# A change to a kernel

A Trainium2 kernel in raw Bass. Each change is traced through the code before it is run; then its result is given, and at the end why.

## The inputs

From the reference program:

~~~python
kernel_name = 'mk_conv_preact_d2_conv_nchw256_f6e5a5'
~~~

The reference program's inputs, by name, type and shape:

~~~text
x: float32 [1, 256, 96, 96]
L0_conv_Wq: float32 [256, 256]
L0_conv_bq: float32 [256]
L0_conv_Wk: float32 [256, 256]
L0_conv_bk: float32 [256]
L0_conv_Wv: float32 [256, 256]
L0_conv_bv: float32 [256]
L1_conv_Wc: float32 [256, 256]
L1_conv_bc: float32 [256]
L1_conv_Woff: float32 [4, 2, 256]
L1_conv_boff: float32 [4, 2]
L1_conv_Wwt: float32 [4, 256]
L1_conv_bwt: float32 [4]
~~~

## The kernel

This version passes the check below. Parts that the changes do not touch are left out, as marked.

~~~python
import itertools
from contextlib import ExitStack
import numpy as np
import concourse.bass as bass
from concourse import mybir
F32 = mybir.dt.float32
BF16 = mybir.dt.bfloat16
F32R = mybir.dt.float32r
U32 = mybir.dt.uint32
ALU = mybir.AluOpType
ACT = mybir.ActivationFunctionType
AX_X = mybir.AxisListType.X
ds = bass.ds
P = 128
C, H, W = 256, 96, 96
HW = H * W
CB = C // P
NT = HW // P
GROUPS = 32
PER_GROUP = C // GROUPS
EPS = 1e-5
HEADS = 4
NFLOW = 3 * HEADS
NPROJ = C + NFLOW
LEVELS = 255.0
ROUND = 1.5 * 2.0 ** 23
CHUNK = 512
NCH = HW // CHUNK
QCH = 768
NQ = HW // QCH
QT = QCH // P
CUT = int(0.05 * (H // 2))
SPLITS = 3
ROWS = 32
STACK = SPLITS * ROWS
BLOCKS = 8
THIRD = HW // 3
THIRD_TILES = THIRD // P
def bf16_bits(a):
    u = np.ascontiguousarray(a, np.float32).view(np.uint32).astype(np.uint64)
    return ((u + 0x7FFF + ((u >> 16) & 1)) >> 16).astype(np.uint16)
def from_bits(b):
    return (b.astype(np.uint32) << 16).view(np.float32)
def split3(a):
    out = []
    for _ in range(SPLITS):
        out.append(bf16_bits(a.astype(np.float32)))
        a = a - from_bits(out[-1])
    return out
def high_bits(a):
    u = a.astype(np.float32).view(np.uint32).astype(np.uint64)
    return (((u + 0x7FF + ((u >> 12) & 1)) >> 12) << 12).astype(np.uint32).view(np.float32)
def shape_constants():
# ... lines 54 to 58 left out
    def phase(ab):
        return 2 * np.pi * ((ab[0] * yy + ab[1] * xx) % W) / W
# ... lines 61 to 96 left out
def build(nc, x, WqT, bq, WvT, bv, WpT, bp, out):
# ... lines 98 to 101 left out
    table = nc.dram_tensor("table", (HW + W, 2 * C), F32, kind="Internal").ap()
    with ExitStack() as ctx:
        def sb(name, shape, dt=F32):
            return ctx.enter_context(nc.sbuf_tensor(name, shape, dt))
        def sem(name):
            return ctx.enter_context(nc.semaphore(name))
        ps = ctx.enter_context(nc.psum_tensor("ps", [P, 8, CHUNK], F32))
# ... lines 109 to 116 left out
        def link(eng, ins):
            linked[0] += 1
            ins.then_inc(link_sem, 1)
            eng.wait_ge(link_sem, linked[0])
        def mark(ins):
            linked[0] += 1
            ins.then_inc(link_sem, 1)
            return linked[0]
        col = {}
        def column(name, n=1):
            if name not in col:
                col[name] = (sum(w for _, w in col.values()), n)
            a, w = col[name]
            return small[:, a:a + w]
# ... lines 131 to 138 left out
        with ExitStack() as c0:
            def sb0(name, shape, dt=F32):
                return c0.enter_context(nc.sbuf_tensor(name, shape, dt))
            v = sb0("v", [P, CB, HW])
            pick_mask = sb0("pick_mask", [P, (3 * C + CHUNK) // 2])
            pick = pick_mask[:, 0:3 * C // 2].bitcast(BF16).rearrange("p (t c) -> p t c", t=3)
            mask = pick_mask[:, 3 * C // 2:].bitcast(BF16)
            wq = sb0("wq", [P, CB, C])
            wvs = sb0("wvs", [P, CB, C])
            bqs = sb0("bqs", [P, C], BF16)
            ones = sb0("ones", [P, P], BF16)
            with ExitStack() as c1:
                def sb1(name, shape, dt=F32):
                    return c1.enter_context(nc.sbuf_tensor(name, shape, dt))
                ana = sb1("ana", [P, NT, P], BF16)
                wv = sb1("wv", [P, CB, C])
                stats = sb1("stats", [P, CB, NCH, 6])
                mxs = sb1("mxs", [P, CB, NQ])
                mns = sb1("mns", [P, CB, NQ])
                a_ring = [sb1(f"a_ring{i}", [P, QCH]) for i in range(2)]
                t_ring = [sb1(f"t_ring{i}", [P, QCH]) for i in range(2)]
                u_ring = [sb1(f"u_ring{i}", [P, QCH], BF16) for i in range(2)]
                bq_parts = sb1("bq_parts", [3, 3 * P])
                bq3 = sb1("bq3", [3, C])
                bq_rest, bq_sum, bq_row = (t_ring[1][0:3, i * C:(i + 1) * C] for i in range(3))
                bqp = [bq_parts[:, i * P:(i + 1) * P].bitcast(BF16) for i in range(3)]
                qt_ring = [sb1(f"qt_ring{i}", [P, QT, P], BF16) for i in range(2)]
                PIECES = 6
                x_landed = [[sem(f"x_landed{t}{i}") for i in range(PIECES)] for t in range(CB)]
                w_landed = sem("w_landed")
                ana_landed = sem("ana_landed")
                c_landed = sem("c_landed")
                bq_landed = sem("bq_landed")
                stats_done = sem("stats_done")
                mean_in = sem("mean_in")
# ... lines 174 to 183 left out
                abs_free = sem("abs_free")
                minmax_done = sem("minmax_done")
# ... lines 186 to 188 left out
                u_ready = sem("u_ready")
# ... lines 190 to 195 left out
                def q_psum(slot):
                    return ps[:, 2 * slot, 0:QCH // 2].bitcast(BF16)
                PRE_CHUNKS = NQ
                PRE = CB * PRE_CHUNKS
                FOURS = NQ // 4
                assert NCH - PRE_CHUNKS == CB * FOURS
                with nc.Block(no_gpsimd_drain=True) as block:
                    @block.sync
                    def _(sp):
                        n = HW // PIECES
                        for t in range(CB):
                            for i in range(PIECES):
                                sp.dma_start(xs[:, t, i * n:(i + 1) * n], x_c[t][:, i * n:(i + 1) * n]) \
                                    .then_inc(x_landed[t][i], 16)
                                if t == 0 and i == 0:
                                    sp.dma_start(group[:, :], k_["group"]).then_inc(c_landed, 16)
                                    sp.dma_start(ident[:, :], k_["ident"]).then_inc(c_landed, 16)
                        sp.dma_start(wv[:, :, :], WvT.rearrange("(t p) n -> p t n", p=P)).then_inc(w_landed, 16)
                        sp.dma_start(column("bvp"), bv).then_inc(w_landed, 16)
                        sp.dma_start(ana[:, :, :], k_["ana"].bitcast(BF16)).then_inc(ana_landed, 16)
                        sp.dma_start(identb[:, :], k_["identb"].bitcast(BF16)).then_inc(bq_landed, 16)
                        sp.dma_start(wq[:, :, :], WqT.rearrange("(t p) n -> p t n", p=P)).then_inc(bq_landed, 16)
                        sp.dma_start(wp[:, :, :], WpT.rearrange("(t p) n -> p t n", p=P)).then_inc(bq_landed, 16)
                        sp.dma_start(pick, k_["pick"].bitcast(BF16)).then_inc(bq_landed, 16)
                        for r in range(3):
                            sp.dma_start(bq3[r:r + 1, :], bq.rearrange("(a n) -> a n", a=1)).then_inc(bq_landed, 16)
                        sp.dma_start(column("eye3")[0:3, :], k_["ident"][0:3, 0:3]).then_inc(bq_landed, 16)
                        sp.wait_ge(bq_landed, 16 * 8)
                        sp.wait_ge(ana_landed, 16)
                    @block.vector
                    def _(dve):
                        V = nc.vector
                        V.memset(column("one"), 1.0).then_inc(cst_ready, 1)
                        V.memset(column("eps"), EPS).then_inc(cst_ready, 1)
                        V.memset(ones[:, :], 1.0).then_inc(cst_ready, 1)
                        V.memset(bqs[:, :], 0.0).then_inc(cst_ready, 1)
                        V.memset(mask, 0.0).then_inc(cst_ready, 1)
                        per = NCH // PIECES
                        for t in range(CB):
                            for i in range(PIECES):
                                dve.wait_ge(x_landed[t][i], 16)
                                for j in range(i * per, (i + 1) * per):
                                    V.bn_stats(stats[:, t, j, :], xs[:, t, j * CHUNK:(j + 1) * CHUNK]).then_inc(stats_done, 1)
                        dve.wait_ge(stats_done, NCH * CB)
                        for t in range(CB):
                            V.bn_aggr(column("mv")[:, 2 * t:2 * t + 2],
                                      stats[:, t, :, :].rearrange("p a b -> p (a b)")).then_inc(mean_in, 1)
                        dve.wait_ge(mean_in, CB)
                        dve.wait_ge(mean_out, 1)
                        mv = column("mv").rearrange("p (t k) -> p k t", k=2)
                        link(dve, V.tensor_copy(column("mg"), ps[:, 7, 0:2]))
                        link(dve, V.tensor_tensor(column("d"), mv[:, 0, :], column("mg"), ALU.subtract))
                        link(dve, V.tensor_tensor(column("mean"), column("d"), column("d"), ALU.mult))
                        V.tensor_tensor(column("e"), column("mean"), mv[:, 1, :], ALU.add).then_inc(var_in, 1)
                        dve.wait_ge(var_out, 1)
                        V.tensor_scalar(column("var"), ps[:, 7, 2:4], EPS, None, ALU.add).then_inc(std_in, 1)
                        dve.wait_ge(std_out, 1)
                        link(dve, V.reciprocal(column("rstd"), column("std")))
                        V.scalar_tensor_tensor(column("nmr"), column("mg"), -1.0, column("rstd"), ALU.mult, ALU.mult) \
                            .then_inc(norm_ready, 1)
                        dve.wait_ge(w_landed, 32)
                        for t in range(CB):
                            V.tensor_scalar(wvs[:, t, :], wv[:, t, :], column("rstd")[:, t:t + 1], None,
                                            ALU.mult).then_inc(wvs_ready, 1)
                        dve.wait_ge(norm_ready, 1)
                        dve.wait_ge(bvp_out, 1)
                        V.tensor_tensor(column("bvp"), column("bvp"), ps[:, 7, 4:6], ALU.add).then_inc(bvp_ready, 1)
                        for t in range(CB):
                            with dve.Fori(0, NQ // 2) as j:
                                for u in range(2):
                                    dve.wait_ge(abs_ready, j * 2 + (t * NQ + u + 1))
                                    V.tensor_reduce(mxs[:, t, ds(j * 2 + u, 1)], a_ring[u][:, :], AX_X, ALU.max) \
                                        .then_inc(minmax_done, 1)
                                    V.tensor_reduce(mns[:, t, ds(j * 2 + u, 1)], a_ring[u][:, :], AX_X, ALU.min) \
                                        .then_inc(abs_free, 1)
                            dve.wait_ge(minmax_done, NQ * (t + 1))
                            dve.wait_ge(abs_free, NQ * (t + 1))
                            one = slice(t, t + 1)
                            link(dve, V.tensor_reduce(column("mx_")[:, one], mxs[:, t, :], AX_X, ALU.max))
                            link(dve, V.tensor_reduce(column("mn")[:, one], mns[:, t, :], AX_X, ALU.min))
                            link(dve, V.tensor_tensor(column("ptp")[:, one], column("mx_")[:, one], column("mn")[:, one],
                                                      ALU.subtract))
                            link(dve, V.reciprocal(column("rp")[:, one], column("ptp")[:, one]))
                            link(dve, V.tensor_scalar(column("sc")[:, one], column("rp")[:, one],
                                                      LEVELS * (1 + 2.0 ** -22), None, ALU.mult))
                            link(dve, V.scalar_tensor_tensor(column("less_mn")[:, one], column("ptp")[:, one],
                                                             -(0.5 - 2.0 ** -16) / (LEVELS * (1 + 2.0 ** -22)),
                                                             column("mn")[:, one], ALU.mult, ALU.subtract))
                            dve.sem_inc(scale_ready, 1)
                        dve.sem_inc(u_ready, 2)
                        def rounded(n, u):
                            dve.wait_ge(abs_free, n + (CB * NQ + 1))
                            dve.wait_ge(transposed, n + 1)
                            V.tensor_scalar(u_ring[u][:, :], t_ring[u][:, :], ROUND, -ROUND,
                                            ALU.add, ALU.add).then_inc(u_ready, 1)
                        def q_out(n, u):
                            dve.wait_ge(transposed, n + 3)
                            dve.wait_ge(qt_free, n + 1)
                            V.tensor_copy(qt_ring[u][:, :, :].rearrange("p a b -> p (a b)"), q_psum(u)).then_inc(qt_ready, 1)
                        rounded(0, 0)
                        rounded(1, 1)
                        with dve.Fori(1, CB * NQ // 2) as j:
                            for u in range(2):
                                q_out(j * 2 + (u - 2), u)
                                rounded(j * 2 + u, u)
                        for u in range(2):
                            q_out(CB * NQ - 2 + u, u)
                    @block.gpsimd
                    def _(pool):
                        G = nc.gpsimd
                        done = [0]
                        def chain(ins):
                            done[0] += 1
                            ins.then_inc(bias_step, 1)
                            pool.wait_ge(bias_step, done[0])
                        pool.wait_ge(bq_landed, 16 * 8)
                        pool.wait_ge(cst_ready, 5)
                        chain(G.tensor_copy(bqp[0], bq3[:, :]))
                        chain(G.tensor_tensor(bq_rest, bq3[:, :], bqp[0], ALU.subtract))
                        chain(G.tensor_copy(bqp[1], bq_rest))
                        chain(G.tensor_tensor(bq_rest, bq_rest, bqp[1], ALU.subtract))
                        chain(G.tensor_copy(bqp[2], bq_rest))
                        for i in range(3):
                            o = bq_row if i else bq_sum
                            chain(G.tensor_scalar(o, bqp[i], column("eye3")[0:3, i:i + 1], 0.0, ALU.mult, ALU.add))
                            if i:
                                chain(G.tensor_tensor(bq_sum if i == 1 else bqs[0:3, :], bq_sum, bq_row, ALU.add))
                        for t in range(CB):
                            chain(G.tensor_scalar(wp[:, t, C:C + 2 * HEADS], wp[:, t, C:C + 2 * HEADS], W / (W - 1.0), 0.0, ALU.mult, ALU.add))
                        for t in range(CB):
                            pool.wait_ge(scale_ready, t + 1)
                            with pool.Fori(0, NQ // 2) as j:
                                for u in range(2):
                                    n = j * 2 + (t * NQ + u)
                                    pool.wait_ge(abs_ready, n + (CB * NQ + 1))
                                    pool.wait_ge(u_ready, n + 1)
                                    pool.sem_inc(a_seen, 1)
                                    nc.gpsimd.tensor_scalar(t_ring[u][:, :], a_ring[u][:, :], column("less_mn")[:, t:t + 1],
                                                            column("sc")[:, t:t + 1], ALU.add, ALU.mult).then_inc(abs_free, 1)
                    @block.scalar
                    def _(act):
                        S = nc.scalar
                        act.wait_ge(std_in, 1)
                        S.activation(column("std"), column("var"), ACT.Sqrt).then_inc(std_out, 1)
                        def absolute(t, j, u):
                            S.activation(a_ring[u][:, :], xs[:, t, ds(j * (2 * QCH) + u * QCH, QCH)], ACT.Abs,
                                         scale=column("rstd")[:, t:t + 1], bias=column("nmr")[:, t:t + 1]).then_inc(abs_ready, 1)
                        def v_out(n, chunk, ob, slot):
                            act.wait_ge(v_psum, n + 1)
                            S.activation(v[:, ob, ds(chunk * CHUNK, CHUNK)], ps[:, 4 + slot, :], ACT.Identity,
                                         bias=column("bvp")[:, ob:ob + 1]).then_inc(v_free, 1)
                        half = NQ // 2
                        act.wait_ge(norm_ready, 1)
                        absolute(0, 0, 0)
                        absolute(0, 0, 1)
                        act.wait_ge(bvp_ready, 1)
                        for t in range(CB):
                            with act.Fori(0, half - 1) as j:
                                for u in range(2):
                                    n = j * 2 + (t * NQ + u)
                                    act.wait_ge(abs_free, n + 1)
                                    absolute(t, j + 1, u)
                                    v_out(n, j + t * half, u, u)
                            for u in range(2):
                                n = (t + 1) * NQ - 2 + u
                                act.wait_ge(abs_free, n + 1)
                                absolute((t + 1) % CB, 0, u)
                                v_out(n, n // 2, u, u)
                        def two_steps(t, pair):
                            nxt = (t, pair + 1) if pair + 1 < half else (t + 1, 0)
                            for u in range(2):
                                act.wait_ge(abs_free, t * NQ + 2 * pair + u + CB * NQ + 1)
                                absolute(nxt[0], nxt[1], u)
                        for i in range(CB * FOURS):
                            t, j = i // FOURS, i % FOURS
                            two_steps(t, 2 * j)
                            if i > 0:
                                v_out(PRE + i - 1, PRE_CHUNKS + i - 1, 0, 0)
                            if i < CB * FOURS - 1:
                                two_steps(t, 2 * j + 1)
                        v_out(PRE + CB * FOURS - 1, NCH - 1, 0, 0)
                    @block.tensor
                    def _(pe):
                        T = nc.tensor
                        pe.wait_ge(c_landed, 32)
                        pe.wait_ge(mean_in, CB)
                        T.matmul(ps[:, 7, 0:2], group[:, :], column("mv").rearrange("p (t k) -> p k t", k=2)[:, 0, :],
# ... lines 383 to 396 left out
                        def v_unit(n, chunk, ob):
                            pe.wait_ge(v_free, n + 1)
                            for kb in range(CB):
                                m = T.matmul(ps[:, 4 + ob, :], wvs[:, kb, ob * P:(ob + 1) * P],
                                             xs[:, kb, ds(chunk * CHUNK, CHUNK)], start=kb == 0, stop=kb == CB - 1)
                            m.then_inc(v_psum, 1)
# ... lines 403 to 406 left out
                        def turn(n, u):
                            pe.wait_ge(u_ready, n + 3)
                            for i in range(QT):
                                m = T.transpose(q_psum(u)[:, i * P:(i + 1) * P], u_ring[u][:, i * P:(i + 1) * P], identb[:, :])
                            m.then_inc(transposed, 1)
                        def v_quarter(n, chunk, i):
                            if i == 0:
                                pe.wait_ge(v_free, n + 2)
                            h, kb = i // 2, i % 2
                            m = T.matmul(ps[:, 4, h * (CHUNK // 2):(h + 1) * (CHUNK // 2)], wvs[:, kb, 0:P],
                                         xs[:, kb, ds(chunk * CHUNK + h * (CHUNK // 2), CHUNK // 2)], start=kb == 0, stop=kb == 1)
                            if i == 3:
                                m.then_inc(v_psum, 1)
# ... lines 420 to 432 left out
                        def coef_psum(t):
                            return ps[:, 6, t * P:(t + 1) * P]
                        def nothing(t, start):
                            T.matmul(coef_psum(t), mask[:, 0:P], mask[:, 0:P], start=start, stop=not start, skip_group_check=True)
# ... lines 437 to 446 left out
            with ExitStack() as c3:
                SLOTS = 3
# ... lines 449 to 456 left out
                ROUNDS = NCH // 3
                TPC = CHUNK // P
                LAG = 4
                def chunk_of(n):
                    return n % 3 * ROUNDS + n // 3
                def columns(n):
                    return slice(chunk_of(n) * CHUNK, (chunk_of(n) + 1) * CHUNK)
                with ExitStack() as c2:
                    def sb2(name, shape, dt=F32):
                        return c2.enter_context(nc.sbuf_tensor(name, shape, dt))
# ... lines 467 to 502 left out
                EARLY_V = [(12, 5), (13, 7)]
                STEP_V = [(14, 6), (15, 7), (16, 6), (17, 7)]
                LATE_V = EARLY_V + STEP_V
                def late_v_of(n):
                    return max(0, chunk_of(n) - LATE_V[0][0] + 1)
                def spread_banks(n):
                    return (6, 7) if n < NCH - LAG else ((0, 1), (2, 3), (4, 5), (0, 1))[n - (NCH - LAG)]
                def sb3(name, shape, dt=F32):
                    return c3.enter_context(nc.sbuf_tensor(name, shape, dt))
                QUAD = 4 * C
                FLOWS = slice(C, C + 2 * HEADS)
                HEADS_COLS = slice(C, NPROJ)
                SKIP = float(2 ** 20)
                PAIRS = NT // 2
                ON_DVE = [[(k, q) for k in range(HEADS) for q in range(n[k])] for n in ((3, 3, 2, 2), (3, 2, 2, 2))]
                ON_PE = [[(k, q) for k in range(HEADS) for q in range(4) if (k, q) not in mine] for mine in ON_DVE]
                ND = [len(mine) for mine in ON_DVE]
                NP = [len(mine) for mine in ON_PE]
                HALF = 5
                TURNS = []
# ... lines 523 to 527 left out
                PLACE = {a: i for i, a in enumerate(itertools.chain(*TURNS))}
                SIZES = [1, 3, 8] + [12] * 5
                MOST = max(SIZES)
                FIRST = [sum(SIZES[:g]) for g in range(len(SIZES))]
                assert sum(SIZES) == NT
                GROUP_OF = [g for g, n in enumerate(SIZES) for _ in range(n)]
                UP_FRONT = 3
                FLOWS_AHEAD = 20
# ... lines 536 to 554 left out
                DIAGS = 4
                assert max(NP) < 8
                MORE = 4
# ... lines 558 to 561 left out
                DONE_PAIRS = QUAD // (2 * P)
                DONE_GROUPS = PAIRS // DONE_PAIRS
                places += [xs[:, cb, i * QUAD:(i + 1) * QUAD] for i in range(DONE_GROUPS) for cb in range(CB)]
                FIRST_DONE = len(places) - DONE_GROUPS * CB
                JOINS = [2 * DONE_PAIRS * i + 22 for i in range(DONE_GROUPS)]
# ... lines 567 to 618 left out
                PE_SUM, DVE_SUM, TURNED, PROJECT = (0, 1), 2, (3, 4), (5, 6)
                LAST = PAIRS - 1
                LAST_TURNED, LAST_PROJECT = (TURNED[LAST % 2], PE_SUM[0]), (PROJECT[LAST % 2], 7)
                def flow_bank(g):
                    return (1, 4, 5)[g] if g < UP_FRONT else 7
                def added_by(t, n):
                    return PLACE[t, n] + 1
                def last_of_head(t, k):
                    return max(n for n, (head, _) in enumerate(ON_DVE[t % 2]) if head == k)
                def diags_by(t):
                    return (t // 2) * sum(NP) + sum(NP[:t % 2 + 1])
                with nc.Block(no_gpsimd_drain=True) as block:
                    @block.sync
                    def _(sp):
                        sp.dma_start(sel[:, :, :], k_["sel"]).then_inc(sel_landed, 16)
                        sp.dma_start(bias_row[:, :], bp.rearrange("(a n) -> a n", a=1).broadcast_to([P, NPROJ])).then_inc(grid_landed, 16)
                        sp.dma_start(grid[:, :, :], k_["grid"]).then_inc(grid_landed, 16)
                        sp.wait_ge(zeros_ready, 1)
                        sp.dma_start(table[0:W, 0:C], zeros).then_inc(edges_stored, 16)
                        sp.dma_start(table[HW:HW + W, C:2 * C], zeros).then_inc(edges_stored, 16)
                        def store(n):
                            u = n % SLOTS
                            for h in range(2):
                                sp.wait_ge(stage_ready, 2 * n + h + 1)
                                r = chunk_of(n) * CHUNK + h * 2 * P
                                sp.dma_start(table[r + W:r + W + 2 * P, 0:C].rearrange("(a p) c -> p a c", p=P),
                                             stage[u][h]).then_inc(stored[u], 16)
                                sp.dma_start(table[r:r + 2 * P, C:2 * C].rearrange("(a p) c -> p a c", p=P),
                                             stage[u][h]).then_inc(stored[u], 16)
                        for n in range(NCH):
                            store(n)
                        for p in range(LAST):
                            sp.wait_ge(out_ready, p + 1)
                            sp.dma_start(out_c[:, :, p * 2 * P:(p + 1) * 2 * P], xs[:, :, p * 2 * P:(p + 1) * 2 * P]) \
                                .then_inc(written[p // DONE_PAIRS], 16)
                        for i in range(2):
                            sp.wait_ge(out_ready, LAST + 1 + i)
                            here = slice((NT - 2 + i) * P, (NT - 1 + i) * P)
                            sp.dma_start(out_c[:, :, here], xs[:, :, here]).then_inc(written[LAST // DONE_PAIRS], 16)
                        for i in range(DONE_GROUPS):
                            sp.wait_ge(written[i], 16 * (DONE_PAIRS + (i == LAST // DONE_PAIRS)))
                    @block.gpsimd
                    def _(pool):
                        def synthesis(n):
                            nc.gpsimd.dma_start(syn_ring[n % 2][:, :], k_["syn"][:, columns(n)]).then_inc(syn_landed[n % 2], 16)
                        synthesis(0)
                        synthesis(1)
                        nc.gpsimd.memset(zeros, 0.0).then_inc(zeros_ready, 1)
                        pool.wait_ge(grid_landed, 32)
                        nc.gpsimd.tensor_scalar(bias_row[:, FLOWS], bias_row[:, FLOWS], W / (W - 1.0), 0.0, ALU.mult, ALU.add) \
                            .then_inc(bias_row_ready, 1)
                        pool.wait_ge(bias_row_ready, 1)
                        nc.gpsimd.tensor_tensor(grid[:, :, :], grid[:, :, :],
                                                bias_row[:, None, HEADS_COLS].broadcast_to([P, NT, NFLOW]), ALU.add) \
                            .then_inc(grid_ready, 1)
                        for n in range(NCH + LAG):
                            if n + 2 < NCH:
                                pool.wait_ge(parts_ready, 2 * n + 2)
                                synthesis(n + 2)
                            if n < LAG:
                                continue
                            pool.wait_ge(y_ready, n - LAG + 1)
                            here = columns(n - LAG)
                            for cb in range(CB):
                                nc.gpsimd.tensor_tensor(xs[:, cb, here], xs[:, cb, here], v[:, cb, here], ALU.add) \
                                    .then_inc(x1_ready, 1)
                        nc.gpsimd.memset(more[:, :, :], 0.0).then_inc(more_filled, 1)
                        for u in range(len(stored)):
                            pool.wait_ge(stored[u], 64 * (NCH // len(stored)))
                        pool.wait_ge(edges_stored, 32)
                        pool.wait_ge(more_filled, 1)
                        for t in range(NT):
                            if t in FIRST:
                                pool.wait_ge(index_ready, GROUP_OF[t] + 1)
                            for k in range(HEADS):
                                a = place_of[t, k]
                                if earlier[t, k]:
                                    pool.wait_ge(added, added_by(earlier[t, k][0], last_of_head(*earlier[t, k])))
                                    pool.wait_ge(combined, earlier[t, k][0] + 1)
                                elif a >= FIRST_DONE:
                                    pool.wait_ge(written[(a - FIRST_DONE) // CB], 16 * DONE_PAIRS)
                                nc.gpsimd.indirect_dma_start(places[a], None, table,
                                                             bass.IndirectOffsetOnAxis(ap=index[:, t, k:k + 1], axis=0),
                                                             bounds_check=HW + W - 1, oob_is_err=False) \
                                    .then_inc(landed[a], 16)
                    @block.vector
                    def _(dve):
                        V = nc.vector
# ... lines 707 to 713 left out
                        def square_sums(n):
                            for cb in range(CB):
                                dve.wait_ge(sq_ready, 2 * n + cb + 1)
                                if n >= 2:
                                    dve.wait_ge(q_ready, 2 * (n - 2) + 2)
                                V.tensor_tensor(s2_ring[n % 2][cb][:, :], sq_ring[cb][:, :], ps[:, 2 * cb + 1, :],
                                                ALU.add).then_inc(s2_ready, 1)
                        def maxima(n, h):
                            dve.wait_ge(q_ready, 2 * n + h + 1)
                            if n >= 6:
                                dve.wait_ge(m_folded, 4 * (n // 3 - 1))
                            V.tensor_reduce(row_max[n // 3 % 2][:, n % 3, 2 * h:2 * h + 2, :],
                                            ps[:, 4 + h, :].rearrange("p (t g r) -> p t r g", t=2, r=BLOCKS), AX_X, ALU.max) \
                                .then_inc(max_done, 1)
                        def fold(r):
# ... lines 729 to 732 left out
                            for t in range(1, 3):
                                so_far = part[0] if t == 1 else m_f[:, :, :]
                                cut = 3 * t % BLOCKS
                                V.tensor_tensor(m_f[:, :, cut:BLOCKS], so_far[:, :, cut:BLOCKS], part[t][:, :, 0:BLOCKS - cut],
                                                ALU.max).then_inc(m_folded, 1)
                                V.tensor_tensor(m_f[:, :, 0:cut], so_far[:, :, 0:cut], part[t][:, :, BLOCKS - cut:BLOCKS],
                                                ALU.max).then_inc(m_folded, 1)
                                dve.wait_ge(m_folded, 4 * r + 2 * t)
                            link(dve, V.tensor_copy(m_p[:, :, 0, :], m_f[:, :, :]))
# ... lines 742 to 745 left out
                        def product(n):
                            dve.wait_ge(mask_psum, n + 1)
                            if late_v_of(n):
                                dve.wait_ge(late_v_out, late_v_of(n))
                            a = spread_banks(n)[0]
                            V.scalar_tensor_tensor(v[:, :, columns(n)], ps[:, a:a + 2, :], 1.0, v[:, :, columns(n)],
                                                   ALU.add, ALU.mult).then_inc(y_ready, 1)
                        def stat(n):
                            for cb in range(CB):
                                dve.wait_ge(x1_ready, 2 * n + cb + 1)
                                V.bn_stats(stats[:, cb, n, :], xs[:, cb, columns(n)]).then_inc(stats1_done, 1)
# ... lines 757 to 793 left out
                        V.tensor_tensor(wps[:, :, HEADS_COLS], wp[:, :, HEADS_COLS],
                                        column("rstd1")[:, :, None].broadcast_to([P, CB, NFLOW]), ALU.mult).then_inc(wps_ready, 1)
                        dve.wait_ge(wide_ready, 1)
                        for t in range(CB):
                            V.tensor_scalar(mg_wide[:, t, :], ones_row[:, :], column("mg")[:, t:t + 1], None,
                                            ALU.mult).then_inc(wide_ready, 1)
                        dve.wait_ge(grid_ready, 1)
                        def pairs_of(a, i):
                            return a.rearrange("p t (k c) -> p t k c", c=2)[:, :, :, i]
                        def locate(g):
# ... lines 804 to 823 left out
                            V.scalar_tensor_tensor(index[:, t0:t0 + n, :], pairs_of(far[:, r, :], 1), SKIP, row[:, r, :],
                                                   ALU.mult, ALU.add).then_inc(index_ready, 1)
                            V.tensor_tensor(off[:, r, :], low[:, r, :], at, ALU.subtract).then_inc(off_ready, 1)
                        def soften(g):
                            n = SIZES[g]
                            r = slice(0, n)
                            logit = pos[:, r, 2 * HEADS:NFLOW]
                            link(dve, V.tensor_reduce(top[:, r], logit, AX_X, ALU.max))
                            V.tensor_tensor(expo[:, r, :], logit, top[:, r, None].broadcast_to([P, n, HEADS]), ALU.subtract) \
                                .then_inc(expo_in, 1)
                        def weigh(g):
# ... lines 835 to 850 left out
                            V.tensor_reduce(wsum[:, t0:t0 + n], weights[:, t0:t0 + n, :, :].rearrange("p t k q -> p t (k q)"),
                                            AX_X, ALU.add).then_inc(weights_ready, 1)
                        to_all = ps[:, 2, None, HEADS_COLS]
                        def shift(a, b):
                            return V.tensor_tensor(grid[:, a:b, :], to_all.broadcast_to([P, b - a, NFLOW]), grid[:, a:b, :], ALU.add)
# ... lines 856 to 863 left out
                        for t in range(CB):
                            V.tensor_scalar(wps[:, t, 0:C], wp[:, t, 0:C], column("rstd1")[:, t:t + 1], None,
                                            ALU.mult).then_inc(wps_ready, 1)
                        weigh(1)
                        dve.wait_ge(bias_out, 2)
# ... lines 869 to 873 left out
                        def add(t, n):
# ... lines 875 to 885 left out
                            if n == 0:
                                if p >= 1:
                                    dve.wait_ge(added, added_by(t - 2, ND[i] - 1))
                                V.tensor_scalar(to, corner, weight, None, ALU.mult).then_inc(added, 1)
                            else:
                                dve.wait_ge(added, added_by(t, n - 1))
                                V.scalar_tensor_tensor(to, corner, weight, ps[:, DVE_SUM, i * C:(i + 1) * C],
                                                       ALU.mult, ALU.add).then_inc(added, 1)
                        def join(t):
                            p, i = t // 2, t % 2
                            dve.wait_ge(combined, t + 1)
                            dve.wait_ge(added, added_by(t, ND[i] - 1))
                            V.tensor_tensor(sums[p % 2][:, i, :], ps[:, PE_SUM[i], 0:C], sums[p % 2][:, i, :], ALU.add) \
                                .then_inc(joined, 1)
                        def result(p):
                            dve.wait_ge(projected, p + 1)
                            here = xs[:, :, p * 2 * P:(p + 1) * 2 * P]
                            V.tensor_tensor(here, ps[:, PROJECT[p % 2], :].rearrange("p (c n) -> p c n", c=CB), here,
                                            ALU.add).then_inc(out_ready, 1)
# ... lines 905 to 931 left out
                    def _(act):
                        S = nc.scalar
                        def v_out(i):
                            chunk, bank = LATE_V[i]
                            act.wait_ge(late_v_psum, i + 1)
                            S.activation(v[:, 1, chunk * CHUNK:(chunk + 1) * CHUNK], ps[:, bank, :], ACT.Identity,
                                         bias=column("bvp")[:, 1:2]).then_inc(late_v_out, 1)
                        def square(n, cb):
                            act.wait_ge(parts_ready, 2 * n + cb + 1)
                            if n >= 1:
                                act.wait_ge(s2_ready, 2 * (n - 1) + cb + 1)
                            S.activation(sq_ring[cb][:, :], ps[:, 2 * cb, :], ACT.Square, scale=1.0 / HW)
                            S.activation(ps[:, 2 * cb + 1, :], ps[:, 2 * cb + 1, :], ACT.Square, scale=1.0 / HW) \
                                .then_inc(sq_ready, 1)
                        def root(n, cb):
                            act.wait_ge(s2_ready, 2 * n + cb + 1)
                            S.activation(s2_ring[n % 2][cb][:, :], s2_ring[n % 2][cb][:, :], ACT.Sqrt).then_inc(root_ready, 1)
                        def mask_out(r):
                            act.wait_ge(m_turned, r + 1)
                            S.copy(mask[0:SPLITS * BLOCKS, :], ps[0:SPLITS * BLOCKS, 5, 0:CHUNK // 2].bitcast(BF16)) \
                                .then_inc(mask_ready, 1)
                        def leave(n, h):
                            act.wait_ge(x1_turned, 2 * n + h + 1)
                            if h == 0 and n >= SLOTS:
                                act.wait_ge(stored[n % SLOTS], 64 * (n // SLOTS))
                            S.copy(stage[n % SLOTS][h].rearrange("p a c -> p (a c)"), ps[:, 6 + h, :]).then_inc(stage_ready, 1)
                        for i in range(len(EARLY_V)):
# ... lines 959 to 979 left out
                        for n in range(NCH - LAG, NCH):
                            for h in range(2):
                                leave(n, h)
                        act.wait_ge(var1_out, 1)
                        S.activation(column("std"), ps[:, 3, 0:2], ACT.Sqrt, bias=column("eps")).then_inc(std1_out, 1)
                        def tents(g):
                            r = slice(0, SIZES[g])
                            act.wait_ge(off_ready, g + 1)
                            if g > 0:
                                act.wait_ge(weights_ready, g)
                            S.activation(tent[:, 0, r, :], off[:, r, :], ACT.Abs).then_inc(dist_ready, 1)
                            S.activation(tent[:, 1, r, :], off[:, r, :], ACT.Abs, bias=column("one")).then_inc(dist_ready, 1)
                            act.wait_ge(expo_in, g + 1)
                            S.activation(expo[:, r, :], expo[:, r, :], ACT.Exp).then_inc(expo_out, 1)
                            act.wait_ge(dist_ready, 2 * g + 2)
                            S.activation(tent[:, :, r, :], tent[:, :, r, :], ACT.Relu, scale=-1.0, bias=column("one")) \
                                .then_inc(tent_ready, 1)
                        def diags(t):
                            if t in FIRST:
                                act.wait_ge(weights_ready, GROUP_OF[t] + 1)
                            if t >= DIAGS:
                                act.wait_ge(combined, t - DIAGS + 1)
                            for n, (k, q) in enumerate(ON_PE[t % 2]):
                                S.activation(diag[t % DIAGS][n], ident[:, :], ACT.Copy, scale=weights[:, t, k, q:q + 1]) \
                                    .then_inc(diag_ready, 1)
                        def diag_sums(t):
                            if t >= DIAGS:
                                act.wait_ge(projected, (t - DIAGS) // 2 + 1)
                            S.activation(diag_sum[t % DIAGS], ident[:, :], ACT.Copy, scale=wsum[:, t:t + 1]).then_inc(sum_ready, 1)
                        def keep(p):
                            act.wait_ge(turned, p + 1)
                            if p >= 2:
                                act.wait_ge(projected, p - 1)
                            S.copy(sample[p % 2].rearrange("p c n -> p (c n)"), ps[:, TURNED[p % 2], :]).then_inc(sample_ready, 1)
                        for g in range(UP_FRONT):
# ... lines 1015 to 1028 left out
                        for i in range(2):
                            act.wait_ge(turned, LAST + 1 + i)
                            if i == 0:
                                act.wait_ge(projected, LAST - 1)
                            S.copy(sample[LAST % 2][:, :, i * P:(i + 1) * P],
                                   ps[:, LAST_TURNED[i], 0:2 * P].rearrange("p (c n) -> p c n", c=CB)).then_inc(sample_ready, 1)
                    @block.tensor
                    def _(pe):
                        T = nc.tensor
                        def v_unit(i):
                            chunk, bank = LATE_V[i]
                            if i >= 2:
                                pe.wait_ge(late_v_out, i - 1)
                            for kb in range(CB):
                                m = T.matmul(ps[:, bank, :], wvs[:, kb, P:2 * P], xs[:, kb, chunk * CHUNK:(chunk + 1) * CHUNK],
                                             start=kb == 0, stop=kb == CB - 1)
                            m.then_inc(late_v_psum, 1)
                        def parts(n):
                            pe.wait_ge(syn_landed[n % 2], 16 * (n // 2 + 1))
                            for cb in range(CB):
                                if n >= 1:
                                    pe.wait_ge(s2_ready, 2 * (n - 1) + cb + 1)
                                for i in range(2):
                                    m = T.matmul(ps[:, 2 * cb + i, :], stack[:, i, cb * P:(cb + 1) * P], syn_ring[n % 2][:, :],
                                                 start=True, stop=True)
                                m.then_inc(parts_ready, 1)
                        def queries(n, h):
                            pe.wait_ge(root_ready, 2 * n + 2)
                            if n >= 1:
                                pe.wait_ge(max_done, 2 * (n - 1) + h + 1)
                            for i in range(2 * h, 2 * h + 2):
                                o = ps[:, 4 + h, (i % 2) * C:(i % 2 + 1) * C]
                                T.matmul(o, ones[:, :], bqs[:, :], start=True, stop=False)
                                for kb in range(CB):
                                    m = T.matmul(o, s2_ring[n % 2][kb][:, i * P:(i + 1) * P], wq[:, kb, :], start=False,
                                                 stop=kb == CB - 1)
                            m.then_inc(q_ready, 1)
                        def mask_turn(r):
                            pe.wait_ge(m_ready, r + 1)
                            o = ps[0:SPLITS * BLOCKS, 5, 0:CHUNK // 2].bitcast(BF16)
                            for i in range(TPC):
                                m = T.transpose(o[:, i * P:(i + 1) * P], m_p[:, i, :, :].rearrange("p s b -> p (s b)"), identb[:, :])
                            m.then_inc(m_turned, 1)
# ... lines 1072 to 1137 left out
                        def flows(t):
                            g = GROUP_OF[t]
                            i = t - FIRST[g]
                            if i == 0 and g >= UP_FRONT:
                                if g == UP_FRONT:
                                    pe.wait_ge(stage_ready, 2 * NCH)
                                else:
                                    pe.wait_ge(flow_taken, g)
                            for kb in range(CB):
                                m = T.matmul(ps[:, flow_bank(g), i * NFLOW:(i + 1) * NFLOW], xs[:, kb, t * P:(t + 1) * P],
                                             wps[:, kb, C:NPROJ], start=kb == 0, stop=kb == CB - 1)
                            m.then_inc(flow_psum, 1)
                        def broadcast_bias(cols, bank, row):
                            o = ps[:, bank, cols]
                            for kb in range(CB):
                                m = T.matmul(o, mg_wide[:, kb, :], wps[:, kb, cols], start=kb == 0, stop=kb == CB - 1 and not row)
                            if row:
                                m = T.matmul(o, ones_row[0:1, :], bias_row[0:1, cols], start=False, stop=True)
                            m.then_inc(bias_out, 1)
# ... lines 1157 to 1171 left out
                        def combine(t):
                            i = t % 2
                            pe.wait_ge(diag_ready, diags_by(t))
                            if t >= 2:
                                pe.wait_ge(joined, t - 1)
                            for n, (k, q) in enumerate(ON_PE[i]):
                                if n == 0 or ON_PE[i][n - 1][0] != k:
                                    pe.wait_ge(landed[place_of[t, k]], 16 * use_of[t, k])
                                m = T.matmul(ps[:, PE_SUM[i], 0:C], diag[t % DIAGS][n], places[place_of[t, k]][:, q * C:(q + 1) * C],
                                             start=n == 0, stop=n == NP[i] - 1)
                            m.then_inc(combined, 1)
                        def transpose(p):
                            pe.wait_ge(joined, 2 * p + 2)
                            if p >= 2:
                                pe.wait_ge(sample_ready, p - 1)
                            for i in range(2):
                                for cb in range(CB):
                                    a = cb * 2 * P + i * P
                                    m = T.transpose(ps[:, TURNED[p % 2], a:a + P], sums[p % 2][:, i, cb * P:(cb + 1) * P], ident[:, :])
                            m.then_inc(turned, 1)
# ... lines 1192 to 1204 left out
                        def last_transpose(i):
                            pe.wait_ge(joined, NT - 1 + i)
                            if i == 0:
                                pe.wait_ge(sample_ready, LAST - 1)
                            for cb in range(CB):
                                m = T.transpose(ps[:, LAST_TURNED[i], cb * P:(cb + 1) * P], sums[LAST % 2][:, i, cb * P:(cb + 1) * P],
                                                ident[:, :])
                            m.then_inc(turned, 1)
# ... lines 1213 to 1246 left out
def kernel(**inputs):
# ... lines 1248 to 1260 left out
    for name, a in laid.items():
        a = np.ascontiguousarray(a)
        arrays[f"in_{name}_dram"] = a
        args.append(nc.dram_tensor(f"in_{name}_dram", a.shape, _mybir.dt.from_np(a.dtype), kind="ExternalInput").ap())
    args.append(nc.dram_tensor("out_0_dram", (1, C, H, W), _mybir.dt.from_np(np.dtype("float32")),
# ... lines 1266 to 1270 left out
~~~

## The check

Each version is built for the chip and then run in the instruction-level simulator with its race detector on. The run must end, and the outputs must be finite and agree with the reference within bounds. A version can fail by a data race, a semaphore race, a deadlock, NaN or inf, wrong values, a read of memory that it has not written, or a refusal by the build. The simulator fills memory that was never written with NaN and refuses most reads of bytes that still belong to an earlier tile.

## Change 1, to the kernel above

~~~diff
--- before.py
+++ after.py
@@ -23,6 +23,7 @@
 NFLOW = 3 * HEADS
 NPROJ = C + NFLOW
 LEVELS = 255.0
+BIG = float(np.finfo(np.float32).max)
 ROUND = 1.5 * 2.0 ** 23
 CHUNK = 512
 NCH = HW // CHUNK
@@ -155,6 +156,7 @@
                 stats = sb1("stats", [P, CB, NCH, 6])
                 mxs = sb1("mxs", [P, CB, NQ])
                 mns = sb1("mns", [P, CB, NQ])
+                unused = sb1("unused", [P, QCH])
                 a_ring = [sb1(f"a_ring{i}", [P, QCH]) for i in range(2)]
                 t_ring = [sb1(f"t_ring{i}", [P, QCH]) for i in range(2)]
                 u_ring = [sb1(f"u_ring{i}", [P, QCH], BF16) for i in range(2)]
@@ -260,14 +262,15 @@
                         dve.wait_ge(norm_ready, 1)
                         dve.wait_ge(bvp_out, 1)
                         V.tensor_tensor(column("bvp"), column("bvp"), ps[:, 7, 4:6], ALU.add).then_inc(bvp_ready, 1)
+                        link(dve, V.memset(ps[:, 7, 8:9], ROUND))
                         for t in range(CB):
                             with dve.Fori(0, NQ // 2) as j:
                                 for u in range(2):
                                     dve.wait_ge(abs_ready, j * 2 + (t * NQ + u + 1))
-                                    V.tensor_reduce(mxs[:, t, ds(j * 2 + u, 1)], a_ring[u][:, :], AX_X, ALU.max) \
-                                        .then_inc(minmax_done, 1)
-                                    V.tensor_reduce(mns[:, t, ds(j * 2 + u, 1)], a_ring[u][:, :], AX_X, ALU.min) \
-                                        .then_inc(abs_free, 1)
+                                    V.tensor_scalar(unused[:, :], a_ring[u][:, :], 1.0, 0.0, ALU.mult, ALU.max,
+                                                    accum_out=mxs[:, t, ds(j * 2 + u, 1)]).then_inc(minmax_done, 1)
+                                    V.tensor_scalar(unused[:, :], a_ring[u][:, :], 1.0, BIG, ALU.mult, ALU.min,
+                                                    accum_out=mns[:, t, ds(j * 2 + u, 1)]).then_inc(abs_free, 1)
                             dve.wait_ge(minmax_done, NQ * (t + 1))
                             dve.wait_ge(abs_free, NQ * (t + 1))
                             one = slice(t, t + 1)
@@ -286,8 +289,8 @@
                         def rounded(n, u):
                             dve.wait_ge(abs_free, n + (CB * NQ + 1))
                             dve.wait_ge(transposed, n + 1)
-                            V.tensor_scalar(u_ring[u][:, :], t_ring[u][:, :], ROUND, -ROUND,
-                                            ALU.add, ALU.add).then_inc(u_ready, 1)
+                            V.scalar_tensor_tensor(u_ring[u][:, :], t_ring[u][:, :], ROUND, ps[:, 7, 8:9].broadcast_to([P, QCH]),
+                                                   ALU.add, ALU.subtract).then_inc(u_ready, 1)
                         def q_out(n, u):
                             dve.wait_ge(transposed, n + 3)
                             dve.wait_ge(qt_free, n + 1)
~~~

### Trace

**Step 1. The hunks.**
- Hunk 1 adds `BIG`, the largest fp32 value.
- Hunk 2 adds the SBUF tensor `unused`, `[P, QCH]` fp32, in scope c1.
- Hunk 3a adds a VectorE memset of `ps[:, 7, 8:9]` to `ROUND` through `link` (PSUM bank 7, `link_sem`).
- Hunk 3b replaces both `tensor_reduce` calls by `tensor_scalar` with `accum_out`. Both write `unused` and read `a_ring[u]`; one fills `mxs` and increments `minmax_done`, the other fills `mns` and increments `abs_free`.
- Hunk 4 makes `rounded` a `scalar_tensor_tensor` that reads `t_ring[u]` and `ps[:, 7, 8:9]` broadcast to `[128, 768]`, writes `u_ring[u]` and increments `u_ready`.

**Step 2. Space.** `unused` takes 768 × 4 = 3072 bytes per partition. The allocations at lines 109 to 116 and 131 to 138 are left out, so the total cannot be formed.

**Step 3. Is the memset legal, and ordered against TensorE?** It writes one fp32 column at byte 32 of bank 7, a 4-byte dtype, aligned. TensorE writes this bank, matching the reads of columns 0:2, 2:4 and 4:6. VectorE has passed `mean_out`, `var_out` and `dve.wait_ge(bvp_out, 1)` before the memset. The increments of those semaphores sit in lines 383 to 396, which are left out. The printed later TensorE work of this block uses banks 4 and 5 (`v_unit`, `v_quarter`), banks 0 and 2 (`q_psum`) and bank 6 (`coef_psum`). Lines 437 to 446 are left out. ScalarE's `v_out` reads `ps[:, 4 + slot, :]`. No printed line puts a second engine on bank 7 after `bvp_out`.

**Step 4. The memset's neighbours on VectorE.** The instruction in front reads `ps[:, 7, 4:6]`, bytes 16 to 23, while the memset writes bytes 32 to 35. The bytes are disjoint and the engine is the same, and the Trainium skill's "PSUM — Partial Sum Buffer" defines a bank collision as one between two engines. `link` makes VectorE wait for the memset's completion, so every later read in `rounded` finds the column written. The added `link` raises `linked[0]` by one at build time together with its increment, so the later `link` thresholds move with it.

**Step 5. Who writes `unused`, and in what order?** NQ = 9216 / 768 = 12, so each `Fori` runs j = 0 to 5, and t = 0, 1.
- t=0, j=0, u=0: wait `abs_ready >= 1`. Instruction A (max) writes `unused[:, 0:768]` and `mxs[:, 0, 0]`, and `minmax_done` becomes 1. Instruction B (min) writes `unused[:, 0:768]` again and `mns[:, 0, 0]`, and `abs_free` becomes 1.
- Between A and B there is no wait. A's own increment is on `minmax_done`, and the first wait on it is `dve.wait_ge(minmax_done, NQ * (t + 1))`, with value 12, after the loop.
- t=0, j=0, u=1: wait `abs_ready >= 2`. ScalarE meets this with `absolute(0, 0, 1)`, issued before any wait on `abs_free`, so this A is not ordered after the previous B either.
- t=0, j=3, u=0: wait `abs_ready >= 7`. That increment comes from ScalarE's n = 4, behind `abs_free >= 5`. It covers B of trip 5, but not B of trip 6, and not the A/B pair of trip 7.
- t=1, j=5, u=1: wait `abs_ready >= 24`, then A and B run back to back as before.

All 24 trips hold two writes of the same 3072 bytes per partition with no semaphore between them.

**Step 6. Does the VectorE queue order those writes?** The old pair shared only a read of `a_ring[u]` and wrote different tensors, so the shared destination is new. The Trainium skill's "VectorE: DVE Perf Modes" says that the drain after an operation is a gap between starts and not a fence for data, and that an instruction that is not held starts earlier. By its hold model, both A and B read and write from quadrant 0 of SBUF, so B is not held. The page also counts an accumulator output as a second instruction, which here writes quadrant 0 and changes nothing. What it measured is a read after a write; for two writes on one engine it gives no measurement. The queue is FIFO in issue, which is not a statement about completion. No printed line establishes that A's writes to `unused` have landed before B's begin. That nothing reads `unused` protects the values, but the check counts two unordered VectorE writes to the same memory, and this pair is one from the first trip on.

**Step 7. Do the accumulators give the old values?** `a_ring` holds `Abs` outputs, so every element is at least 0 and below `BIG`. If 0.0 and `BIG` act elementwise, max(a, 0) = a and min(a, BIG) = a. If they act as seeds, they are neutral for max and min. Which operation folds the accumulator in the builder's `tensor_scalar` the Trainium skill does not say. The readers of `mxs` and `mns` still stand behind `minmax_done >= 12, 24` and `abs_free >= 12, 24`.

**Step 8. Semaphore counts.** Each replaced instruction keeps its single increment. `abs_free` reaches 24 from VectorE, then GpSimd adds. `rounded(0, 0)` waits for 25 and `rounded(23, 1)` for 48. `u_ready` starts at 2 and gains one per `rounded`, meeting `turn`'s `n + 3`. ScalarE overwrites `a_ring[u]` after `abs_free`, which B raises, exactly as in the earlier arrangement of increments.

**Step 9. The new `rounded`.** It computes (t + ROUND) − ROUND, and 1.5 × 2^23 = 12582912 is exact in fp32, so the arithmetic equals adding −ROUND. It has one SBUF input and one PSUM input. The PSUM page allows VectorE one tensor input from PSUM, so the operand count is legal. The broadcast keeps partitions in dim 0 and gives the free dim a step of 0. While it reads bank 7, TensorE transposes into banks 0 and 2 and accumulates in banks 4 and 6, per the printed lines. The next printed writes to bank 7 (`EARLY_V`, `flow_bank`) belong to the following block. Its VectorE neighbour `q_out` touches `q_psum(u)` and `qt_ring`, neither shared with `rounded`.

**Step 10. Weighing.** The PSUM constant is written before it is read and meets no second engine in the printed code. The counts are unchanged. A refusal for space or for the `accum_out` form would come first, but no printed line shows one. The write after write on `unused` is present on every schedule, first at t=0, j=0, u=0, ahead of any use of `rounded` or any comparison of values. The uncertainty is whether the detector treats two VectorE writes as ordered by the queue. The forecast is a data race on `unused`.

Verdict before the run: it fails with a data race (chance of passing: 42 in 100).

### Result

The version failed with a data race.

~~~text
RaceCondition: Single-core race (core 0)
WRITE(unused) without proper synchronization with prior op WRITE(unused) which is DVE instruction #55, but this WRITE is only synchronized with DVE instructions through #54.
Prior Instruction I-174 : DVE TensorScalarPtr out=[dt.float32@unused_set:[[768, 128], [1, 768]], dt.float32@mxs_set:R[DVE_tmp_172][[24, 128], [1, 1]]] in=[dt.float32@a_ring0_set:[[768, 128], [1, 768]], 1, 0] op0=AluOpType.mult reverse0=False op1=AluOpType.max reverse1=False apply_transpose=False is_tensor_scalar_addr=False is_scalar_tensor_tensor=False is_tensor_tensor_scan=False negate_second_output=False  update:S[minmax_done]++1
Current Instruction I-177 : DVE TensorScalarPtr out=[dt.float32@unused_set:[[768, 128], [1, 768]], dt.float32@mns_set:R[DVE_tmp_175][[24, 128], [1, 1]]] in=[dt.float32@a_ring0_set:[[768, 128], [1, 768]], 1, 340282346638528860000000000000000000000] op0=AluOpType.mult reverse0=False op1=AluOpType.min reverse1=False apply_transpose=False is_tensor_scalar_addr=False is_scalar_tensor_tensor=False is_tensor_tensor_scan=False negate_second_output=False  update:S[abs_free]++1
~~~

## Trying a fix

Step 5 found this pair: instruction I-174 (max, DVE #55) is A and I-177 (min) is B, both writing `unused` from `a_ring0`. B is synchronized only through #54. A wait on `minmax_done` must precede B, and one on `abs_free` the next A.

~~~diff
--- before.py
+++ after.py
@@ -270,6 +270,8 @@
                                     V.tensor_scalar(unused[:, :], a_ring[u][:, :], 1.0, 0.0, ALU.mult, ALU.max,
                                                     accum_out=mxs[:, t, ds(j * 2 + u, 1)]).then_inc(minmax_done, 1)
+                                    dve.wait_ge(minmax_done, j * 2 + (t * NQ + u + 1))
                                     V.tensor_scalar(unused[:, :], a_ring[u][:, :], 1.0, BIG, ALU.mult, ALU.min,
                                                     accum_out=mns[:, t, ds(j * 2 + u, 1)]).then_inc(abs_free, 1)
+                                    dve.wait_ge(abs_free, j * 2 + (t * NQ + u + 1))
                             dve.wait_ge(minmax_done, NQ * (t + 1))
                             dve.wait_ge(abs_free, NQ * (t + 1))
~~~

Each write of `unused` now completes before the next starts, across trips too. Both counts run from 1 to 24, one increment per trip; GpSimd adds to `abs_free` only after `u_ready` rises, behind the wait for 24, so no deadlock or miscounted increment arises. No space is added. The remaining risks are what `accum_out` folds and the PSUM constant in `rounded`, neither yet reached by the run. A pass is likely. Chance of passing: 84 in 100.

The patched version passed the check.

The pass confirms that waits after both writes close the fault, in the loops and across trips, and that folds, counts and `rounded` hold; it does not test the two waits apart, and no chip ran this version. The patch cures the fault with real ordering and keeps the whole change. It gives up any overlap between successive max and min instructions.

## Why change 1 failed

The deciding rule behind the message: a VectorE write must be ordered by a wait or an explicit drain after an earlier VectorE write of the same bytes, and queue order does not count. The earlier `tensor_reduce` calls wrote only `mxs` and `mns`, so they shared no destination.

No printed line reads `unused`, so by the code the values on a chip would not depend on which write lands last (not run).

The trace in hindsight. Steps 5 and 6 decided it and hold. Step 10's doubt is settled: the detector does not take queue order as ordering two VectorE writes. The build accepted `unused` and the `accum_out` form (steps 2, 7, 10). The patched version keeps the `accum_out` operations, the memset and the new `rounded`, so its pass agrees with steps 3, 7, 8 and 9 in the simulator. The left-out TensorE lines on which parts of steps 3 and 9 rest remain unseen. The cross-trip exposure of step 5 is closed by the `abs_free` wait at the end of each trip.

To carry over. When an instruction has a discarded output, as where a `tensor_reduce` becomes an instruction with `accum_out`, treat the discard buffer as a real destination. Check that each VectorE write to it is ordered by a wait or an explicit drain after the previous write of the same bytes, directly or through another engine, both within a trip and across loop trips.
